# Cross-attention, gated feed-forward with two Strassen-style hidden layers, and a residual add

A Trainium2 kernel in Tile, and a series of changes to it. Each change is traced through the code, then its result is given.

The kernel computes attention for eight batches, then, per tile of two batches, a gated projection, two hidden layers of seven block products each, and an output projection added to the attention result. Work is first collected in a `Plan`: each entry names an engine, a weight and the keys it reads and writes, and `issue` then emits the entries by a list-scheduling model that takes the ready entry of highest `rank` on each engine. Tile derives the semaphores from the order in which instructions are emitted, so a reader is safe only if its writer was emitted earlier. SBUF holds `const` and `keep` throughout the planned part, `early` and later `later` on the right side, and `h1p` and later `last` beside them; hidden results of the first three tiles are spilled to DRAM. A check that every weight equals its sign decides whether a general fp32 path runs afterwards.

## The inputs

The reference program's inputs, by name, type and shape:

~~~text
x: float32 [8, 256, 256]
ctx_1024: float32 [8, 120, 256]
L0_ffn_w1_w: float32 [1024, 256]
L0_ffn_w1_s: float32 [1024]
L0_ffn_w2_w: float32 [1024, 256]
L0_ffn_w2_s: float32 [1024]
L0_ffn_h1_w: float32 [1024, 1024]
L0_ffn_h1_s: float32 [1024]
L0_ffn_h2_w: float32 [1024, 1024]
L0_ffn_h2_s: float32 [1024]
L0_ffn_w3_w: float32 [256, 1024]
L0_ffn_w3_s: float32 [256]
~~~

## The kernel

This version passes the check below.

~~~python
from contextlib import ExitStack
import concourse.bass as bass
import concourse.tile as tile
from concourse import mybir
from concourse._compat import with_exitstack
from concourse.masks import make_identity
F32 = mybir.dt.float32
F32R = mybir.dt.float32r
BF16 = mybir.dt.bfloat16
I32 = mybir.dt.int32
AF = mybir.ActivationFunctionType
ALU = mybir.AluOpType
AX = mybir.AxisListType
PSUM = bass.MemoryType.PSUM
DRAM = bass.MemoryType.DRAM
P = 128
NB = 8
S = 256
D = 256
L = 120
NT = 4
N = 2 * S
EPS = 1e-5
GELU_C = 0.044715
GELU_S = 0.7978845608028654
NCH = 22
RING = 4
LAST = 2
FORCE_GENERAL = False
WEIGHT = {1: "11", 2: "12", 3: "s4", 4: "22", 5: "s1", 6: "s2", 7: "21"}
GROUP = {2: "a", 1: "b", 6: "b", 7: "b", 4: "b", 5: "c", 3: "c"}
BANKS = {"a": (0, 1), "c": (2, 3), "b": (4, 5)}
OPENS, CLOSES = (1, 5, 2), (2, 3, 4)
ORDER = (1, 5, 2, 6, 3, 7, 4)
ORDER_FIRST = (1, 2, 5, 6, 3, 7, 4)
ORDER_NEXT = (1, 5, 6, 3, 7, 2, 4)
class Plan:
    def __init__(self):
        self.ops, self.writer, self.readers, self.last = [], {}, {}, {}
    def add(self, engine, weight, emit, r=(), w=(), lag=0.2, early=0.0, chain=None):
        i, deps = len(self.ops), {}
        for k in r:
            if k in self.writer:
                deps[self.writer[k]] = True
            self.readers.setdefault(k, []).append(i)
        for k in w:
            if k in self.writer:
                deps[self.writer[k]] = True
            for j in self.readers.pop(k, ()):
                if j != i:
                    deps[j] = True
            self.writer[k] = i
        if chain is not None:
            if chain in self.last:
                deps.setdefault(self.last[chain], False)
            self.last[chain] = i
        self.ops.append((engine, weight, emit, deps, lag, early))
    def dma(self, engine, weight, emit, mb, r=(), w=(), chain=None):
        n = ("dma", len(self.ops))
        self.add(engine, weight, emit, r=r, w=list(w) + [n], chain=chain)
        self.add("DMA", mb / 0.4, lambda: None, r=list(r) + [n], w=w, lag=2.0,
                 chain=chain and chain + " landed")
    def issue(self, reorder=True):
        ops, n = self.ops, len(self.ops)
        if not reorder:
            for op in ops:
                op[2]()
            return
        users = [[] for _ in range(n)]
        for i, op in enumerate(ops):
            for d, waits in op[3].items():
                users[d].append((i, waits))
        rank = [0.0] * n
        for i in reversed(range(n)):
            tail = max((rank[u] + (ops[i][4] if waits else 0) for u, waits in users[i]), default=0)
            rank[i] = tail + ops[i][1] + ops[i][5]
        missing = [len(op[3]) for op in ops]
        ready = [0.0] * n
        free, avail, order = {}, {}, []
        for i in range(n):
            avail.setdefault(ops[i][0], [])
            free.setdefault(ops[i][0], 0.0)
            if not missing[i]:
                avail[ops[i][0]].append(i)
        while len(order) < n:
            at, engine = min(
                (max(free[e], min(ready[i] for i in c)), e) for e, c in avail.items() if c
            )
            i = max((j for j in avail[engine] if ready[j] <= at), key=lambda j: (rank[j], -j))
            avail[engine].remove(i)
            order.append((at, i))
            free[engine] = end = at + ops[i][1]
            for u, waits in users[i]:
                ready[u] = max(ready[u], end + (ops[i][4] if waits else 0))
                missing[u] -= 1
                if not missing[u]:
                    avail[ops[u][0]].append(u)
        self.order = order
        for _, i in order:
            ops[i][2]()
act = lambda n, ptr=0: 0.17 + 0.09 * ptr + n / 1200
dve = lambda n: 0.16 + n / 960
PE = 0.119
@with_exitstack
def xattn_ffn_kernel(ctx: ExitStack, tc: tile.TileContext, x, ctx_b, wall, scal, s3, out):
    nc = tc.nc
    const = ctx.enter_context(tc.tile_pool(name="const", bufs=1))
    ident = const.tile([P, P], F32, name="ident")
    eps_exp = const.tile([P, 2], F32, name="eps_exp")
    ones = const.tile([P, 1], F32, name="ones")
    sc = const.tile([P, 32], F32, name="sc")
    sc_half = const.tile([P, 8], F32, name="sc_half")
    sc_glu = const.tile([P, 8], F32, name="sc_glu")
    s3b = const.tile([P, D], F32, name="s3b")
    bad = const.tile([P, 1024], BF16, name="bad")
    flag = const.tile([1, 1], I32, name="flag")
    class Attention:
        def __init__(self, pool, n):
            new = lambda name, shape: [pool.tile(shape, F32, name=f"{name}{i}") for i in range(n)]
            self.xb, self.cb = new("xb", [P, 2, D]), new("cb", [P, 2 * L + D])
            self.xn, self.xnT = new("xn", [P, 2, D]), new("xnT", [P, 2, S])
            self.e, self.q = new("ge", [L, S]), new("gq", [L, S])
            self.st, self.mv = new("ln_st", [P, 2, 6]), new("ln_mv", [P, 2, 2])
            self.ve, self.rs = new("ln_ve", [P, 2]), new("ln_rs", [P, 2])
        def load(self, plan, b, i, pieces):
            xv = x[b * S : (b + 1) * S, :].rearrange("(j p) d -> p j d", p=P)
            def load_x(js):
                nc.sync.dma_start(self.xb[i][:, js, :], xv[:, js, :])
            for js in pieces:
                plan.dma("SP", 0.45, lambda js=js: load_x(js), 0.128 * (js.stop - js.start),
                         w=[("xb", i, j) for j in range(js.start, js.stop)])
            plan.dma("SP", 0.45, lambda: nc.sync.dma_start(self.cb[i], ctx_b[b]), 0.25,
                     w=[("cb", i)])
        def run(self, plan, i, js, bank, bank_key, x1, x1_key, finish, early):
            blocks = range(js.start, js.stop)
            nj = len(blocks)
            n = nj * P
            cols = slice(js.start * P, js.stop * P)
            keys = lambda name: [(name, i, j) for j in blocks]
            xb, xn = self.xb[i][:, js, :], self.xn[i][:, js, :]
            cT = self.cb[i][:, : 2 * L].rearrange("p (k l) -> p k l", k=2)
            cN = self.cb[i][:L, 2 * L :]
            xnT, e, q = self.xnT[i][:, :, cols], self.e[i][:, cols], self.q[i][:, cols]
            st, mv = self.st[i][:, js, :], self.mv[i][:, js, :]
            ve, rs = self.ve[i][:, js], self.rs[i][:, js]
            halves = bank[:, : 2 * n].rearrange("p (k c) -> p k c", k=2)
            g = bank[:L, :n]
            y = bank[:, : nj * D].rearrange("p (j d) -> p j d", d=D)
            add = plan.add
            def layernorm(src, src_keys, name):
                def stats():
                    for j in range(nj):
                        nc.vector.bn_stats(st[:, j, :], src[:, j, :])
                def aggregate():
                    for j in range(nj):
                        nc.vector.bn_aggr(mv[:, j, :], st[:, j, :])
                    nc.vector.tensor_scalar_add(ve, mv[:, :, 1], EPS)
                def root():
                    nc.gpsimd.tensor_tensor(rs, ve, eps_exp[:, :nj], op=ALU.pow)
                def norm():
                    for j in range(nj):
                        nc.vector.tensor_scalar(
                            xn[:, j, :], src[:, j, :], mv[:, j, 0:1], rs[:, j : j + 1],
                            op0=ALU.subtract, op1=ALU.mult)
                add("DVE", 0.42 * nj, stats, src_keys, keys("st"))
                add("DVE", 0.17 * nj + 0.15, aggregate, keys("st"), keys("mv"))
                add("POOL", 0.45 + 0.3 * nj, root, keys("mv"), keys("rs") + keys(name))
                add("DVE", 0.42 * nj, norm, src_keys + keys("mv") + keys("rs"), keys("xn"))
            def transposes():
                for j in range(nj):
                    for k in range(2):
                        nc.tensor.transpose(
                            halves[:, k, j * P : (j + 1) * P], xn[:, j, k * P : (k + 1) * P], ident)
            def scores():
                for k in range(2):
                    nc.tensor.matmul(g, lhsT=cT[:, k, :], rhs=xnT[:, k, :],
                                     start=(k == 0), stop=(k == 1))
            def values():
                for j in range(nj):
                    nc.tensor.matmul(y[:, j, :], lhsT=e[:, j * P : (j + 1) * P], rhs=cN,
                                     start=True, stop=True)
            layernorm(xb, keys("xb"), "first")
            add("PE", 0.22 * nj, transposes, keys("xn"), [bank_key])
            add("ACT", act(2 * n), lambda: nc.scalar.copy(xnT, halves), [bank_key], keys("xnT"))
            add("PE", 0.43 * nj, scores, keys("xnT") + [("cb", i)], [bank_key])
            add("ACT", act(n), lambda: nc.scalar.activation(e, g, AF.Square), [bank_key], keys("e"))
            add("DVE", dve(n), lambda: nc.vector.scalar_tensor_tensor(
                q, e, 1.0 / GELU_C, g, op0=ALU.add, op1=ALU.mult), [bank_key] + keys("e"), keys("q"))
            add("ACT", act(n), lambda: nc.scalar.activation(q, q, AF.Tanh, scale=GELU_S * GELU_C),
                [], keys("q"))
            add("DVE", dve(n), lambda: nc.vector.scalar_tensor_tensor(
                e, q, 1.0, e, op0=ALU.add, op1=ALU.mult), keys("q"), keys("e"))
            add("PE", 0.43 * nj, values, keys("e") + [("cb", i)], [bank_key])
            add("DVE", dve(2 * n), lambda: nc.vector.scalar_tensor_tensor(
                x1, y, 0.5, xb, op0=ALU.mult, op1=ALU.add), [bank_key] + keys("xb"), x1_key)
            layernorm(x1, x1_key, "second")
            add("PE", 0.22 * nj, transposes, keys("xn"), [bank_key])
            finish(halves, bank_key, n, early)
    def finish_rows(o, po, x1):
        nc.vector.tensor_mul(o, po, s3b)
        nc.vector.tensor_add(o, o, x1)
    with ExitStack() as es, ExitStack() as wide:
        open_pool = lambda stack, name, **kw: stack.enter_context(
            tc.tile_pool(name=name, bufs=1, **kw))
        keep = open_pool(es, "keep")
        psum = open_pool(es, "psum", space=PSUM)
        dram = open_pool(es, "spill", space=DRAM)
        es.enter_context(tc.manual_schedule())
        mm = [psum.tile([P, N], F32, name=f"mm{i}") for i in range(6)]
        pa = [psum.tile([P, N], F32, name=f"pa{i}") for i in range(2)]
        hi = [keep.tile([P, 4, S], F32R, name=f"hi{i}") for i in range(RING)]
        lo = [keep.tile([P, 4, S], F32R, name=f"lo{i}") for i in range(RING)]
        half = {n: keep.tile([P, 4, N], F32, name=n) for n in ("hb0", "hb1", "hc0", "hc1")}
        p1 = keep.tile([P, 4, S], F32, name="p1")
        u2 = keep.tile([P, 4, S], F32, name="u2")
        p5 = keep.tile([P, 4, S], F32, name="p5")
        w32 = [keep.tile([P, 1024], F32, name=f"w32_{i}") for i in range(2)]
        d = [keep.tile([P, 1024], BF16, name=f"d{i}") for i in range(2)]
        x1 = keep.tile([P, 4, D], F32, name="x1")
        spill = dram.tile([NT, 2, P, 4 * N], F32, name="spill")
        first = es.enter_context(ExitStack())
        h1p = open_pool(first, "h1p")
        h1 = {n: h1p.tile([P, 4, 4, P], F32R, name=f"h1_{n}")
              for n in ("11", "12", "21", "22", "s1", "s2", "s4")}
        early_pool = open_pool(wide, "early", side="right")
        w12 = early_pool.tile([P, 4, 1024], F32R, name="w12")
        xT = [early_pool.tile([P, 2, N], F32R, name=f"xT{i}") for i in range(2)]
        att = Attention(early_pool, 3)
        later = {}
        plan = Plan()
        add = plan.add
        def block_rows(layer, name):
            r, c = int(name[0]) - 1, int(name[1]) - 1
            return wall[4 + 8 * layer + 4 * r :][:4, :, c * 512 : (c + 1) * 512].rearrange(
                "m p f -> p m f")
        def add_dma(mb, into, src, r, w, chain="weights"):
            plan.dma("POOL", 0.8, lambda: nc.gpsimd.dma_start(into(), src(), accum_op=ALU.add),
                     2 * mb, r=r, w=w, chain=chain)
        def load_layer(layer, blocks, order, gate):
            keys = lambda n: [("h", layer, n, m) for m in range(4)]
            view = lambda n: lambda: blocks()[n].rearrange("p m k c -> p m (k c)")
            def load(into, name):
                plan.dma("POOL", 0.8, lambda: nc.gpsimd.dma_start(
                    view(into)(), block_rows(layer, name)), 1.05, r=gate, w=keys(into), chain="weights")
            def negate(into, src):
                add("ACT", act(2048), lambda: nc.scalar.activation(
                    view(into)(), view(src)().bitcast(F32), AF.Copy, scale=-1.0),
                    r=keys(src), w=keys(into))
            def plus(into, name):
                add_dma(1.05, view(into), lambda: block_rows(layer, name), [], keys(into))
            for name in order:
                if name == "s1":
                    load("s1", "21")
                    plus("s1", "22")
                elif name == "s2":
                    negate("s2", "11")
                    add_dma(1.05, view("s2"), lambda: view("s1")().bitcast(F32), keys("s1"), keys("s2"))
                elif name == "s4":
                    negate("s4", "s2")
                    plus("s4", "12")
                elif name == "s3":
                    load("21", "21")
                    negate("21", "21")
                    plus("21", "11")
                else:
                    load(name, name)
        def check_weight(c):
            i = c % 2
            plan.dma("SP", 0.45, lambda: nc.sync.dma_start(w32[i], wall[c]), 0.52, w=[("w32", i)])
            add("ACT", act(1024), lambda: nc.scalar.activation(d[i], w32[i], AF.Sign, scale=-1.0),
                r=[("w32", i)], w=[("d", i)])
            add_dma(0.52, lambda: d[i], lambda: w32[i], [("w32", i)], [("d", i)], None)
            add("DVE", 0.16 + 512 / 960, lambda: nc.vector.tensor_tensor(
                bad, bad, d[i], op=ALU.logical_or), r=[("d", i)], w=["bad"])
        def attention(b, pieces, banks, early):
            t, c, i = b // 2, b % 2, b % 3
            att.load(plan, b, i, pieces)
            for js, (bank, key) in zip(pieces, banks):
                cols = slice(c * S + js.start * P, c * S + js.stop * P)
                xkey = [("xT", c, j) for j in range(js.start, js.stop)]
                def finish(p, bank_key, n, early, cols=cols, xkey=xkey):
                    hi, lo = (v[:, :, cols] for v in xT)
                    add("ACT", act(2 * n), lambda: nc.scalar.copy(hi, p), r=[bank_key], w=xkey)
                    add("DVE", dve(2 * n), lambda: nc.vector.tensor_sub(lo, p, hi.bitcast(F32)),
                        r=[bank_key], w=xkey, early=early)
                kept = t == LAST
                x1v = x1[:, 2 * c + js.start : 2 * c + js.stop, :] if kept else att.xb[i][:, js, :]
                x1_keys = [("x1", 2 * c + j) if kept else ("xb", i, j) for j in range(js.start, js.stop)]
                att.run(plan, i, js, bank, key, x1v, x1_keys, finish, early)
                if not kept:
                    plan.dma("SP", 0.45, lambda js=js, x1v=x1v: nc.sync.dma_start(
                        out[b * S : (b + 1) * S, :].rearrange("(j p) d -> p j d", p=P)[:, js, :], x1v),
                        0.13 * (js.stop - js.start), r=x1_keys,
                        w=[("out", 2 * b + j) for j in range(js.start, js.stop)])
        def gated(names, c=None):
            cs = (0, 1) if c is None else (c,)
            n, cols = len(cs) * S, slice(cs[0] * S, (cs[-1] + 1) * S)
            def products(m, sides):
                for side in range(2):
                    for i in range(2):
                        for k in range(2):
                            first = i == 0 and k == 0
                            nc.tensor.matmul(
                                sides[side],
                                lhsT=w12[:, m // 2, (((m % 2) * 2 + side) * 2 + k) * P :][:, :P],
                                rhs=xT[i][:, k, cols],
                                start=first and (c is None or side == 0),
                                stop=i == 1 and k == 1 and (c is None or side == 1),
                                skip_group_check=True)
            for m in range(8):
                if c is None:
                    banks = BANKS["cba"[m % 3]]
                    sides = [mm[i] for i in banks]
                else:
                    banks = (m % 4,) * 2
                    sides = [mm[m % 4][:, i * n : (i + 1) * n] for i in range(2)]
                b0, b1 = sides
                o = half[names[m // 4]][:, m % 4, cols]
                okey = [(names[m // 4], m % 4, c) for c in cs]
                add("PE", 8 * PE * n / S, lambda m=m, sides=sides: products(m, sides),
                    r=[("w12", m // 2)] + [("xT", c, j) for c in cs for j in range(2)],
                    w=[("mm", i) for i in set(banks)], chain="main", lag=0.3)
                add("ACT", act(n, 1), lambda o=o, b0=b0, m=m: nc.scalar.activation(
                    o, b0, AF.Tanh, scale=sc_half[:, m : m + 1]), r=[("mm", banks[0]), "scales"], w=okey)
                add("DVE", dve(n), lambda o=o, b0=b0: nc.vector.scalar_tensor_tensor(
                    o, o, 1.0, b0, op0=ALU.add, op1=ALU.mult), r=[("mm", banks[0])], w=okey)
                add("DVE", dve(n) + 0.06, lambda o=o, b1=b1, m=m: nc.vector.scalar_tensor_tensor(
                    o, o, sc_glu[:, m : m + 1], b1, op0=ALU.mult, op1=ALU.mult),
                    r=[("mm", banks[1]), "scales"], w=okey)
        slots = {"main": 0, "out": 0}
        def quarter(name, c, ms=slice(0, 4)):
            return lambda: half[name][:, ms, c * S : (c + 1) * S]
        def quarter_keys(name, c):
            return [(name, m, c) for m in range(4)]
        def operand(name, c, ring="main", pieces=(slice(0, 4),)):
            i = slots[ring] % RING if ring == "main" else RING + slots[ring] % 2
            slots[ring] += 1
            for ms in pieces:
                n = (ms.stop - ms.start) * S
                keys = [(name, m, c) for m in range(ms.start, ms.stop)]
                parts = lambda kind: [(kind, i, m) for m in range(ms.start, ms.stop)]
                src = quarter(name, c, ms)
                views = lambda ms=ms: (hi[i][:, ms], lo[i][:, ms])
                def top(src=src, views=views):
                    nc.scalar.copy(views()[0], src())
                def rest(src=src, views=views):
                    h, l = views()
                    nc.vector.tensor_sub(l, src(), h.bitcast(F32))
                add("ACT", act(n), top, r=keys + (["last"] if ring == "out" else []), w=parts("hi"))
                add("DVE", dve(n), rest,
                    r=keys + parts("hi"), w=parts("lo"))
            return i
        def operand_keys(i, ms=range(4)):
            return [(kind, i, m) for kind in ("hi", "lo") for m in ms]
        def hidden(layer, blocks, src, dst, order, banks=BANKS, before={}):
            def combine(into, a, b):
                keys = quarter_keys(*a) + quarter_keys(*b)
                add("DVE", dve(1024), lambda: nc.vector.tensor_tensor(
                    quarter(*into)(), quarter(*a)(), quarter(*b)(), op=ALU.subtract),
                    r=keys, w=quarter_keys(*into))
            b11, b12, b21, b22 = (src[0], 0), (src[0], 1), (src[1], 0), (src[1], 1)
            make = {5: (b11, b12, b11), 6: (b11, b22, b11), 7: (b12, b22, b12), 4: (b21, b21, b11)}
            where = {1: b11, 2: b21, 3: b22, 5: b11, 6: b11, 7: b12, 4: b21}
            flat = lambda tile, b: tile[:, 2 * b : 2 * b + 2, :]
            bank2 = lambda i: mm[i].rearrange("p (m c) -> p m c", m=2)
            def product(p, slot, b):
                w, bank = blocks()[WEIGHT[p]], mm[banks[GROUP[p]][b]]
                for part in (hi[slot], lo[slot]):
                    for m in range(2):
                        for k in range(4):
                            nc.tensor.matmul(
                                bank[:, m * S : (m + 1) * S], lhsT=w[:, 2 * b + m, k, :],
                                rhs=part[:, k, :],
                                start=(p in OPENS and part is hi[slot] and m == 0 and k == 0),
                                stop=(p in CLOSES and part is lo[slot] and m == 1 and k == 3),
                                skip_group_check=True)
            def gelu(name, m, c, src):
                col = 16 + 8 * layer + 4 * (name == dst[1]) + m
                o = lambda: half[name][:, m, c * S : (c + 1) * S]
                return lambda: nc.scalar.activation(
                    o(), o() if src is None else src, AF.Gelu, scale=sc[:, col : col + 1])
            def after(p, b):
                i = banks[GROUP[p]][b]
                key, ms = ("mm", i), (2 * b, 2 * b + 1)
                r, c = {2: (0, 0), 3: (0, 1), 4: (1, 0), 7: (1, 1)}.get(p, (0, 0))
                keys = [(dst[r], m, c) for m in ms]
                if p in (1, 5, 6):
                    name, to = {1: ("p1", p1), 5: ("p5", p5), 6: ("u2", u2)}[p]
                    add("ACT", act(512), lambda: nc.scalar.copy(flat(to, b), bank2(i)),
                        r=[key], w=[(name, b)])
                    return
                if p != 4:
                    name, to = {2: ("p1", p1), 7: ("p5", p5), 3: ("u2", u2)}[p]
                    add("DVE", dve(512), lambda: nc.vector.tensor_tensor(
                        half[dst[r]][:, 2 * b : 2 * b + 2, c * S : (c + 1) * S],
                        flat(to, b), bank2(i), op=ALU.add), r=[key, (name, b)], w=keys)
                for m in ms:
                    src_m = mm[i][:, (m % 2) * S :][:, :S] if p == 4 else None
                    add("ACT", act(S, 1), gelu(dst[r], m, c, src_m),
                        r=[key, "sc"] if p == 4 else ["sc"], w=[(dst[r], m, c)])
            for p in order:
                before.get(p, lambda: None)()
                if p in make:
                    combine(*make[p])
                slot = operand(*where[p])
                for b in range(2):
                    add("PE", 16 * PE, lambda p=p, slot=slot, b=b: product(p, slot, b),
                        r=operand_keys(slot) +
                          [("h", layer, WEIGHT[p], 2 * b + m) for m in range(2)],
                        w=[("mm", banks[GROUP[p]][b])], chain="main", lag=0.3)
                    after(p, b)
        def output(t, src, pieces=(slice(0, 4),)):
            for c in (1, 0):
                slot = [operand(src[0], c, ring="out"), operand(src[1], c, ring="out", pieces=pieces)]
                def products(j, r, ks, slot=slot):
                    for part in (hi[slot[r]], lo[slot[r]]):
                        for k in ks:
                            nc.tensor.matmul(
                                pa[j][:, :D], lhsT=part[:, k, j * P : (j + 1) * P],
                                rhs=later["w3"][:, r, k * D : (k + 1) * D],
                                start=(r == 0 and k == 0 and part is hi[slot[0]]),
                                stop=(r == 1 and k == 3 and part is lo[slot[1]]))
                for r, ks in [(0, slice(0, 4))] + [(1, ks) for ks in pieces]:
                    ks = range(ks.start, ks.stop)
                    for j in range(2):
                        add("PE", 2 * len(ks) * PE,
                            lambda j=j, r=r, ks=ks, products=products: products(j, r, ks),
                            r=operand_keys(slot[r], ks) + ["w3"], w=[("pa", j)], chain="out", lag=0.3)
                for j in range(2):
                    blk, i = 4 * t + 2 * c + j, (2 * c + j) % 2
                    rows = out[blk * P : (blk + 1) * P, :]
                    if t == LAST:
                        add("DVE", 2 * dve(256), lambda j=j, i=i, c=c: finish_rows(
                            later["o"][i], pa[j][:, :D], x1[:, 2 * c + j, :]),
                            r=[("pa", j), ("x1", 2 * c + j), "s3b"], w=[("o", i)])
                        plan.dma("SP", 0.45, lambda rows=rows, i=i: nc.sync.dma_start(
                            rows, later["o"][i]), 0.13, r=[("o", i)])
                    else:
                        add("DVE", dve(256), lambda j=j, i=i: nc.vector.tensor_mul(
                            later["o"][i], pa[j][:, :D], s3b),
                            r=[("pa", j), "s3b"], w=[("o", i)])
                        add_dma(0.13, lambda rows=rows: rows, lambda i=i: later["o"][i],
                                [("o", i)], [("out", blk)], None)
        make_identity(nc, ident)
        nc.scalar.preload_act_table(AF.Gelu)
        nc.vector.memset(eps_exp, -0.5)
        nc.vector.memset(ones, 1.0)
        nc.vector.memset(bad, 0.0)
        one, both = (slice(0, 1), slice(1, 2)), (slice(0, 2),)
        bank = lambda kind, i: ({"mm": mm, "pa": pa}[kind][i], (kind, i))
        plan.dma("SP", 0.4, lambda: nc.sync.dma_start(sc, scal), 0.016, w=["sc"])
        attention(0, one, (bank("mm", 0), bank("mm", 1)), 20.0)
        attention(1, both, (bank("pa", 0),), 10.0)
        plan.dma("SP", 0.4, lambda: nc.sync.dma_start(s3b, s3.partition_broadcast(P)), 0.13, w=["s3b"])
        landed = [("first", 0, 0)]
        def load_w12(c):
            nc.gpsimd.dma_start(w12[:, c : c + 2, :], wall[c : c + 2].rearrange("c p f -> p c f"))
        for c in (0, 2):
            plan.dma("POOL", 0.8, lambda c=c: load_w12(c), 1.05, r=landed,
                     w=[("w12", c), ("w12", c + 1)], chain="weights")
        def scales():
            nc.vector.tensor_scalar_mul(sc_half, sc[:, 0:8], 0.5)
            nc.vector.tensor_mul(sc_glu, sc_half, sc[:, 8:16])
        add("DVE", 0.4, scales, r=["sc"], w=["scales"])
        load_layer(0, lambda: h1, ("11", "12", "s1", "s2", "s4", "s3", "22"), landed)
        def open_later():
            wide.close()
            pool2 = open_pool(es, "later", side="right", reuse_waits="tile")
            later["h2"] = {n: pool2.tile([P, 4, 4, P], F32R, name=f"h2_{n}")
                           for n in ("11", "12", "21", "22", "s1", "s2", "s4")}
            later["w3"] = pool2.tile([P, 2, 1024], F32R, name="w3")
        def open_last():
            first.close()
            pool3 = open_pool(es, "last", reuse_waits="tile")
            half["hd0"] = pool3.tile([P, 4, N], F32, name="hd0")
            half["hd1"] = pool3.tile([P, 4, N], F32, name="hd1")
            later["o"] = [pool3.tile([P, D], F32, name=f"o{i}") for i in range(2)]
            for i in (RING, RING + 1):
                hi.append(pool3.tile([P, 4, S], F32R, name=f"hi{i}"))
                lo.append(pool3.tile([P, 4, S], F32R, name=f"lo{i}"))
        x_h, y_h, z_h = ("hc0", "hc1"), ("hb0", "hb1"), ("hd0", "hd1")
        def next_attention(t):
            for b in (2 * t + 2, 2 * t + 3):
                attention(b, both, (bank("pa", b % 2),), 6.0)
        def second_half():
            gated(y_h, 1)
            next_attention(0)
        for t in range(NT):
            gated(y_h, 0 if t == 0 else None)
            if 0 < t < NT - 1:
                next_attention(t)
            elif t:
                add("POOL", 0.0, open_later, w=[("xT", c, j) for c in range(2) for j in range(2)] +
                    [("w12", c) for c in range(4)] + ["later"])
                load_layer(1, lambda: later["h2"], ("11", "s1", "s2", "s4", "s3", "12", "22"), ["later"])
                plan.dma("POOL", 0.8, lambda: nc.gpsimd.dma_start(
                    later["w3"], wall[20:22].rearrange("c p f -> p c f")), 1.05, r=["later"], w=["w3"])
            if t == 0:
                hidden(0, lambda: h1, y_h, x_h, ORDER_FIRST, before={2: second_half})
            else:
                hidden(0, lambda: h1, y_h, x_h, ORDER)
            if t == 1:
                for c in range(NCH):
                    check_weight(c)
            if t + 1 < NT:
                for r in range(2):
                    plan.dma("SP", 0.45, lambda t=t, r=r: nc.sync.dma_start(
                        spill[t, r], half[x_h[r]].rearrange("p m c -> p (m c)")), 1.05,
                        r=[(x_h[r], m, c) for m in range(4) for c in range(2)], w=[("spill", t, r)])
        add("POOL", 0.0, open_last, w=[("h", 0, n, m) for n in ("11", "12", "21", "22", "s1", "s2", "s4")
                                       for m in range(4)] + ["last"])
        def reload(t, names):
            for r in range(2):
                plan.dma("SP", 0.45, lambda r=r: nc.sync.dma_start(
                    half[names[r]].rearrange("p m c -> p (m c)"), spill[t, r]), 1.05,
                    r=[("spill", t, r), "last"], w=[(names[r], m, c) for m in range(4) for c in range(2)])
        reload(0, z_h)
        hidden(1, lambda: later["h2"], x_h, y_h, ORDER_NEXT,
               dict(BANKS, a=BANKS["b"], b=BANKS["a"]))
        output(3, y_h)
        reload(1, y_h)
        hidden(1, lambda: later["h2"], z_h, x_h, ORDER)
        output(0, x_h)
        reload(2, x_h)
        hidden(1, lambda: later["h2"], y_h, z_h, ORDER)
        output(1, z_h)
        def count():
            tot = const.tile([P, 1], F32, name="tot")
            nc.vector.tensor_reduce(tot, bad, axis=AX.X, op=ALU.max)
            nc.vector.tensor_scalar(tot, tot, 0.0, None, op0=ALU.not_equal)
            later["tot"] = tot
        add("DVE", 1.4, count, r=["bad"], w=["tot"], early=15.0)
        add("PE", 0.2, lambda: nc.tensor.matmul(
            pa[0][0:1, 0:1], lhsT=later["tot"], rhs=ones, start=True, stop=True), r=["tot"], w=[("pa", 0)])
        add("DVE", 0.2, lambda: nc.vector.tensor_copy(flag, pa[0][0:1, 0:1]), r=[("pa", 0)])
        hidden(1, lambda: later["h2"], x_h, y_h, ORDER)
        output(2, y_h, (slice(0, 2), slice(2, 4)))
        plan.issue()
    inexact = nc.values_load(flag[0:1, 0:1])
    with tc.If(inexact == 0 if FORCE_GENERAL else inexact != 0):
        with ExitStack() as es:
            wpool = es.enter_context(tc.tile_pool(name="gw", bufs=1))
            gbuf = es.enter_context(tc.tile_pool(name="gbuf", bufs=1))
            acts = es.enter_context(tc.tile_pool(name="gacts", bufs=2))
            work = es.enter_context(tc.tile_pool(name="gwork", bufs=2))
            ppa = es.enter_context(tc.tile_pool(name="gppa", bufs=1, space=PSUM))
            pmm = es.enter_context(tc.tile_pool(name="gpmm", bufs=4, space=PSUM))
            pout = es.enter_context(tc.tile_pool(name="gpout", bufs=2, space=PSUM))
            wg = []
            for c in range(NCH):
                w = wpool.tile([P, 1024], F32, tag=f"g{c}", name=f"g{c}")
                nc.sync.dma_start(w, wall[c])
                wg.append(w)
            att = Attention(gbuf, 1)
            xT = gbuf.tile([P, 2, S], F32, name="xTg")
            x1 = gbuf.tile([P, 2, D], F32, name="x1g")
            bank = ppa.tile([P, N], F32, name="gpa")
            for b in range(NB):
                plan = Plan()
                att.load(plan, b, 0, (slice(0, 2),))
                att.run(plan, 0, slice(0, 2), bank, "pa", x1, ["x1"],
                        lambda p, key, n, early: plan.add("ACT", 0.6, lambda: nc.scalar.copy(xT, p)), 0.0)
                plan.issue(reorder=False)
                h = []
                for m in range(8):
                    ps = []
                    for side in range(2):
                        p = pmm.tile([P, S], F32, tag="mm", name="mmg")
                        for k in range(2):
                            nc.tensor.matmul(
                                p, lhsT=wg[m // 2][:, (((m % 2) * 2 + side) * 2 + k) * P :][:, :P],
                                rhs=xT[:, k, :], start=(k == 0), stop=(k == 1))
                        ps.append(p)
                    o = acts.tile([P, S], F32, tag=f"h{m}", name=f"h{m}")
                    nc.scalar.activation(o, ps[0], AF.Tanh, scale=sc_half[:, m : m + 1])
                    nc.vector.scalar_tensor_tensor(o, o, 1.0, ps[0], op0=ALU.add, op1=ALU.mult)
                    nc.vector.scalar_tensor_tensor(
                        o, o, sc_glu[:, m : m + 1], ps[1], op0=ALU.mult, op1=ALU.mult)
                    h.append(o)
                for layer in range(2):
                    g = []
                    for m in range(8):
                        p = pmm.tile([P, S], F32, tag="mm", name="mmg")
                        for k in range(8):
                            nc.tensor.matmul(p, lhsT=wg[4 + 8 * layer + m][:, k * P : (k + 1) * P],
                                             rhs=h[k], start=(k == 0), stop=(k == 7))
                        o = acts.tile([P, S], F32, tag=f"h{m}", name=f"h{m}")
                        col = 16 + 8 * layer + m
                        nc.scalar.activation(o, p, AF.Gelu, scale=sc[:, col : col + 1])
                        g.append(o)
                    h = g
                for j in range(2):
                    po = pout.tile([P, D], F32, tag="po", name="pog")
                    for k in range(8):
                        nc.tensor.matmul(
                            po, lhsT=h[k][:, j * P : (j + 1) * P],
                            rhs=wg[20 + k // 4][:, (k % 4) * D : (k % 4 + 1) * D],
                            start=(k == 0), stop=(k == 7))
                    o = work.tile([P, D], F32, tag="o", name="og")
                    finish_rows(o, po, x1[:, j, :])
                    nc.sync.dma_start(out[(2 * b + j) * P :][:P, :], o)
def kernel(**inputs):
    import numpy as np
    import concourse.bacc as bacc
    from concourse.bass_utils import run_bass_kernel_spmd
    a = {k: np.asarray(v) for k, v in inputs.items()}
    w = lambda n: a[f"L0_ffn_{n}"]
    lay = lambda y: y.reshape(y.shape[0] // P, P, -1, P).transpose(0, 3, 2, 1)
    w12 = np.stack([lay(w("w1_w")), lay(w("w2_w"))], axis=2)
    w12 = w12.reshape(4, 2, P, 512).transpose(0, 2, 1, 3).reshape(4, P, 1024)
    h1 = lay(w("h1_w")).reshape(8, P, 1024)
    h2 = lay(w("h2_w")).reshape(8, P, 1024)
    w3 = w("w3_w").T.reshape(2, 4, P, D).transpose(0, 2, 1, 3).reshape(2, P, 1024)
    wall = np.concatenate([w12, h1, h2, w3], axis=0)
    col = lambda n: w(n).reshape(8, P).T
    scal = np.concatenate([col("w1_s"), col("w2_s"), col("h1_s"), col("h2_s")], axis=1)
    c = a["ctx_1024"]
    ctxT = c.transpose(0, 2, 1).reshape(NB, 2, P, L).transpose(0, 2, 1, 3).reshape(NB, P, 2 * L)
    ctxN = np.pad(c, ((0, 0), (0, P - L), (0, 0)))
    arrays = {
        "x_d": a["x"].reshape(NB * S, D),
        "ctx_d": np.concatenate([ctxT, ctxN], axis=2),
        "wall_d": wall,
        "scal_d": scal,
        "s3_d": w("w3_s"),
    }
    arrays = {k: np.ascontiguousarray(v) for k, v in arrays.items()}
    nc = bacc.Bacc("TRN2", target_bir_lowering=False, num_devices=1, dynamic_dma_scratch_size=4096)
    args = [
        nc.dram_tensor(k, v.shape, mybir.dt.from_np(v.dtype), kind="ExternalInput").ap()
        for k, v in arrays.items()
    ]
    o = nc.dram_tensor("out_d", (NB * S, D), F32, kind="ExternalOutput").ap()
    with tile.TileContext(nc) as tc:
        xattn_ffn_kernel(tc, *args, o)
    r = run_bass_kernel_spmd(nc, [arrays], core_ids=[0])
    return r.results[0]["out_d"].reshape(NB, S, D)
~~~

## The check

Each version is built for the chip and then run in the instruction-level simulator with its race detector on. The run must end, and the outputs must be finite and agree with the reference within bounds. A version can fail by a data race (a PSUM bank conflict among them), a semaphore race, a deadlock, NaN or inf, wrong values, a read of memory that it has not written, or a refusal by the build. The simulator fills memory that was never written with NaN and refuses most reads of bytes that still belong to an earlier tile. Tile gives a tile its slot at its first write; tiles of one tag take their slots in the order in which the code first writes them, while other ready work may be reordered; a deadlock over slots is found when the kernel is built.

## Change 1, to the kernel above

~~~diff
--- before.py
+++ after.py
@@ -321,7 +321,7 @@
                     r=[("w12", m // 2)] + [("xT", c, j) for c in cs for j in range(2)],
                     w=[("mm", i) for i in set(banks)], chain="main", lag=0.3)
                 add("ACT", act(n, 1), lambda o=o, b0=b0, m=m: nc.scalar.activation(
-                    o, b0, AF.Tanh, scale=sc_half[:, m : m + 1]), r=[("mm", banks[0]), "scales"], w=okey)
+                    o, b0, AF.Tanh, scale=sc_half[:, m : m + 1]), r=[("mm", banks[0])], w=okey)
                 add("DVE", dve(n), lambda o=o, b0=b0: nc.vector.scalar_tensor_tensor(
                     o, o, 1.0, b0, op0=ALU.add, op1=ALU.mult), r=[("mm", banks[0])], w=okey)
                 add("DVE", dve(n) + 0.06, lambda o=o, b1=b1, m=m: nc.vector.scalar_tensor_tensor(
~~~

The change drops the "scales" key from the reads declared for the Tanh activation in gated. Two things are to be checked: whether scales() is still emitted before the first Tanh that reads sc_half, and whether the entry that reads sc_glu still gives scales() a reader that ranks it early among the DVE work.

`issue` emits, on each engine, the ready entry of highest `rank`. The first Tanh waits for `gated`'s first product, which reads `("xT", 0, 0)` and `("xT", 0, 1)`, so for all of attention 0; those weights and lags sum past 16 in model time. The load of `sc` is ready from 0. Even behind all seven x and context loads of attentions 0 to 2 it starts on SP at 3.15 and on DMA at 4.7, and with lag 2.0 `scales` is ready by 6.8.

Near 7.0 DVE finishes attention 1's `aggregate`. Attention 0 then waits for transposes, copy, scores and Square until past 8.3, and attention 1 waits for `root` until past 8.4. DVE takes `scales` in that gap, about 9 before the first Tanh.

The `sc_glu` entry still has `r=[("mm", banks[1]), "scales"]`. Behind it lies the remaining main chain of products, so `scales` outranks attention 2's layernorm, and the load of `sc` outranks those of `s3b` and `check_weight`. Tile therefore sees `sc_half` written first and makes the Tanh wait.

Verdict: it passes the check.

Result: the version passed the check.

## Change 2, on top of change 1

~~~diff
--- before.py
+++ after.py
@@ -326,7 +326,7 @@
                     o, o, 1.0, b0, op0=ALU.add, op1=ALU.mult), r=[("mm", banks[0])], w=okey)
                 add("DVE", dve(n) + 0.06, lambda o=o, b1=b1, m=m: nc.vector.scalar_tensor_tensor(
                     o, o, sc_glu[:, m : m + 1], b1, op0=ALU.mult, op1=ALU.mult),
-                    r=[("mm", banks[1]), "scales"], w=okey)
+                    r=[("mm", banks[1])], w=okey)
         slots = {"main": 0, "out": 0}
         def quarter(name, c, ms=slice(0, 4)):
             return lambda: half[name][:, ms, c * S : (c + 1) * S]
@@ -397,7 +397,7 @@
                 for m in ms:
                     src_m = mm[i][:, (m % 2) * S :][:, :S] if p == 4 else None
                     add("ACT", act(S, 1), gelu(dst[r], m, c, src_m),
-                        r=[key, "sc"] if p == 4 else ["sc"], w=[(dst[r], m, c)])
+                        r=[key] if p == 4 else [], w=[(dst[r], m, c)])
             for p in order:
                 before.get(p, lambda: None)()
                 if p in make:
~~~

The change removes the remaining "scales" key in gated and the "sc" key from the Gelu activations in hidden. Two things are to be checked: whether the load of sc is emitted before every instruction that reads sc, and whether scales(), with no declared reader, is emitted before the first reads of sc_half and sc_glu.

Only `scales` now declares a read of "sc", and nothing declares a read of "scales". The SP entry of the load ranks 0.4 + 0.2 + 0.04 + 2.0 + 0.4, about 3, below the ten other loads ready at the start. SP runs out of those near 4.5 and emits it, long before any Gelu. The reads of `sc` itself are in order.

`scales` also needs the load's DMA entry, whose rank is 2.44. The model's one DMA engine takes higher ranks first: from 4.7 two `w32` loads of 1.3, from 7.3 two `w12` loads of 2.6, from 12.6 the loads "11", "12" and "21" of 2.6 each, until 20.4. Two accumulations onto `d` of 2.6 are by then also waiting. So `sc` starts no earlier than 25.6, and `scales` is ready past 27.

Attention 0, favoured by its `early` of 20.0, sums to about 16.5 up to the first product, and with waits the first Tanh falls near 20. It is emitted with `scale=sc_half[:, m : m + 1]` before `scales` writes `sc_half`. The `sc_glu` read has the same fault but follows the Tanh through `okey`, so the unwritten `sc_half` is read first.

Verdict: it reads memory that it has not written, or goes out of bounds.

Result: the version read memory that it had not written, or went out of bounds.

~~~text
RuntimeError: Attempt to read data for sbuf tensor sc_half_62 (id: 10) accessed memory that's uninitialized
~~~

## Change 3, on top of change 1

~~~diff
--- before.py
+++ after.py
@@ -397,7 +397,7 @@
                 for m in ms:
                     src_m = mm[i][:, (m % 2) * S :][:, :S] if p == 4 else None
                     add("ACT", act(S, 1), gelu(dst[r], m, c, src_m),
-                        r=[key, "sc"] if p == 4 else ["sc"], w=[(dst[r], m, c)])
+                        r=[key] if p == 4 else [], w=[(dst[r], m, c)])
             for p in order:
                 before.get(p, lambda: None)()
                 if p in make:
~~~

The change removes the "sc" key from the reads declared for the Gelu activations in hidden. Two things are to be checked: whether the load of sc is emitted before the first Gelu that reads its columns, and whether scales() is emitted before the first Tanh that reads sc_half, with only the sc_glu entry declaring "scales".

The first Gelu belongs to product 2 of `hidden(0, ...)`. It writes `(dst[r], m, c)`, whose last writer is the DVE addition, and that reads `("mm", i)` from product 2. The product reads `operand_keys(slot)`, built from `(src[1], 0)`, which `gated` finished in the entry declaring `r=[("mm", banks[1]), "scales"]`. `scales` reads "sc". `issue` emits no entry while `missing` is above 0, so the chain puts the load of `sc` before that Gelu. Every other Gelu hangs on a product in the same way.

The `sc_glu` entry passes its long tail to `scales` and to the load of `sc`, which so outranks the `s3b` and `check_weight` loads. Even after seven x and context loads it starts on DMA at 4.7, and with lag 2.0 `scales` is ready by 6.8. Near 7.0 DVE has done attention 1's `aggregate`; attention 0 waits for Square until past 8.3 and attention 1 for `root` until past 8.4. DVE emits `scales` there. The first Tanh needs all of attention 0 and a product, past 16, so `sc_half` is written before it is read.

Verdict: it passes the check.

Result: the version passed the check.

## Change 4, on top of change 1

~~~diff
--- before.py
+++ after.py
@@ -326,7 +326,7 @@
                     o, o, 1.0, b0, op0=ALU.add, op1=ALU.mult), r=[("mm", banks[0])], w=okey)
                 add("DVE", dve(n) + 0.06, lambda o=o, b1=b1, m=m: nc.vector.scalar_tensor_tensor(
                     o, o, sc_glu[:, m : m + 1], b1, op0=ALU.mult, op1=ALU.mult),
-                    r=[("mm", banks[1]), "scales"], w=okey)
+                    r=[("mm", banks[1])], w=okey)
         slots = {"main": 0, "out": 0}
         def quarter(name, c, ms=slice(0, 4)):
             return lambda: half[name][:, ms, c * S : (c + 1) * S]
~~~

The change drops the "scales" key from the gated entry that multiplies by sc_glu, leaving that key without a reader. Two things are to be checked: whether scales(), ranked by its own weight alone, is emitted before the first reads of sc_half and sc_glu, and whether the "sc" reads in hidden keep the load of sc early on the SP queue.

With no reader, `scales` ranks 0.4, below every other DVE entry, so DVE emits it only when nothing else there is ready. Near 7.0 DVE ends attention 1's `aggregate` and takes attention 2's `stats`, 0.84 long, until 7.8. Attention 2's `aggregate` is then ready 0.2 later, attention 0's next entry waits for Square until past 8.3, and attention 1's `norm` waits for `root` until past 8.4. At 7.8 `scales` stands alone and is emitted, provided `sc` has landed. The first Tanh needs two layernorms, the attention products and `gated`'s first product, past 16. The `sc_glu` entry follows the Tanh through `okey`, so both scale tiles are written before they are read.

The Gelu entries of `hidden` still read "sc". Behind those of tile 0 lie the spill, further tiles and the layer-1 passes, so the load outranks `s3b` and `check_weight` on both SP and DMA. It follows the seven x and context loads: SP from 3.15 to 3.55, DMA at 4.7, lag 2.0, landed by 6.8, ahead of the gap at 7.8.

Verdict: it passes the check.

Result: the version passed the check.

## Change 5, to the kernel above

~~~diff
--- before.py
+++ after.py
@@ -216,7 +216,7 @@
         p5 = keep.tile([P, 4, S], F32, name="p5")
         w32 = [keep.tile([P, 1024], F32, name=f"w32_{i}") for i in range(2)]
         d = [keep.tile([P, 1024], BF16, name=f"d{i}") for i in range(2)]
-        x1 = keep.tile([P, 4, D], F32, name="x1")
+        x1 = keep.tile([P, 2 * NB, D], F32, name="x1")
         spill = dram.tile([NT, 2, P, 4 * N], F32, name="spill")
         first = es.enter_context(ExitStack())
         h1p = open_pool(first, "h1p")
~~~

The change enlarges x1 in the keep pool from 4 to 2 * NB blocks of D columns. Two things are to be checked: whether keep fits in SBUF beside every set of pools open with it, from h1p and early to later and last, and whether the writes and reads of x1 still address the same blocks.

Per partition, `keep` holds eight `hi` and `lo` tiles of 4 KiB, four `half` tiles of 8, `p1`, `u2` and `p5` of 4 each, two `w32` of 4 and two `d` of 2: 88 KiB. `x1` grows from 4 KiB to 16 × 256 × 4 bytes, 16 KiB, so `keep` is 104 KiB. `h1p` has seven tiles of 8 KiB, 56. `early` takes about 54 KiB and still fits. `later` has seven `h2` tiles of 8 KiB and `w3` of 8, 64 KiB.

`open_later` closes only `wide`. `h1p` closes in `open_last`, which writes every `("h", 0, n, m)` key and so waits for the layer-0 products of the last tile; those follow `gated` in chain "main". `later` thus opens beside `keep` and `h1p`: 104 + 56 + 64 = 224 KiB. The Trainium skill's SBUF page gives 224 KiB active per partition, and `const`, with `ident`, `s3b` and `bad`, and the 4096-byte DMA scratch must fit too. The build cannot place `later`.

The accesses to `x1` stay at blocks `2 * c + j`, 0 to 3, and are unharmed.

Verdict: the build refuses it.

Result: the version was refused by the build.

~~~text
ValueError: Not enough space for pool "later" with 64 kb per partition, max_allocated=0 in MemoryType.SB. There was 56.03125 kb per partition left
  Pool allocated at kernel.py:203
  line 635, in kernel: xattn_ffn_kernel(tc, *args, o)
~~~

## Change 6, on top of change 4

~~~diff
--- before.py
+++ after.py
@@ -25,7 +25,6 @@
 GELU_S = 0.7978845608028654
 NCH = 22
 RING = 4
-LAST = 2
 FORCE_GENERAL = False
 WEIGHT = {1: "11", 2: "12", 3: "s4", 4: "22", 5: "s1", 6: "s2", 7: "21"}
 GROUP = {2: "a", 1: "b", 6: "b", 7: "b", 4: "b", 5: "c", 3: "c"}
@@ -216,7 +215,7 @@
         p5 = keep.tile([P, 4, S], F32, name="p5")
         w32 = [keep.tile([P, 1024], F32, name=f"w32_{i}") for i in range(2)]
         d = [keep.tile([P, 1024], BF16, name=f"d{i}") for i in range(2)]
-        x1 = keep.tile([P, 4, D], F32, name="x1")
+        x1 = keep.tile([P, 2 * NB, D], F32, name="x1")
         spill = dram.tile([NT, 2, P, 4 * N], F32, name="spill")
         first = es.enter_context(ExitStack())
         h1p = open_pool(first, "h1p")
@@ -283,15 +282,9 @@
                     add("ACT", act(2 * n), lambda: nc.scalar.copy(hi, p), r=[bank_key], w=xkey)
                     add("DVE", dve(2 * n), lambda: nc.vector.tensor_sub(lo, p, hi.bitcast(F32)),
                         r=[bank_key], w=xkey, early=early)
-                kept = t == LAST
-                x1v = x1[:, 2 * c + js.start : 2 * c + js.stop, :] if kept else att.xb[i][:, js, :]
-                x1_keys = [("x1", 2 * c + j) if kept else ("xb", i, j) for j in range(js.start, js.stop)]
-                att.run(plan, i, js, bank, key, x1v, x1_keys, finish, early)
-                if not kept:
-                    plan.dma("SP", 0.45, lambda js=js, x1v=x1v: nc.sync.dma_start(
-                        out[b * S : (b + 1) * S, :].rearrange("(j p) d -> p j d", p=P)[:, js, :], x1v),
-                        0.13 * (js.stop - js.start), r=x1_keys,
-                        w=[("out", 2 * b + j) for j in range(js.start, js.stop)])
+                x1v = x1[:, 2 * b + js.start : 2 * b + js.stop, :]
+                att.run(plan, i, js, bank, key, x1v,
+                        [("x1", 2 * b + j) for j in range(js.start, js.stop)], finish, early)
         def gated(names, c=None):
             cs = (0, 1) if c is None else (c,)
             n, cols = len(cs) * S, slice(cs[0] * S, (cs[-1] + 1) * S)
@@ -397,7 +390,7 @@
                 for m in ms:
                     src_m = mm[i][:, (m % 2) * S :][:, :S] if p == 4 else None
                     add("ACT", act(S, 1), gelu(dst[r], m, c, src_m),
-                        r=[key, "sc"] if p == 4 else ["sc"], w=[(dst[r], m, c)])
+                        r=[key] if p == 4 else [], w=[(dst[r], m, c)])
             for p in order:
                 before.get(p, lambda: None)()
                 if p in make:
@@ -427,20 +420,12 @@
                             lambda j=j, r=r, ks=ks, products=products: products(j, r, ks),
                             r=operand_keys(slot[r], ks) + ["w3"], w=[("pa", j)], chain="out", lag=0.3)
                 for j in range(2):
-                    blk, i = 4 * t + 2 * c + j, (2 * c + j) % 2
-                    rows = out[blk * P : (blk + 1) * P, :]
-                    if t == LAST:
-                        add("DVE", 2 * dve(256), lambda j=j, i=i, c=c: finish_rows(
-                            later["o"][i], pa[j][:, :D], x1[:, 2 * c + j, :]),
-                            r=[("pa", j), ("x1", 2 * c + j), "s3b"], w=[("o", i)])
-                        plan.dma("SP", 0.45, lambda rows=rows, i=i: nc.sync.dma_start(
-                            rows, later["o"][i]), 0.13, r=[("o", i)])
-                    else:
-                        add("DVE", dve(256), lambda j=j, i=i: nc.vector.tensor_mul(
-                            later["o"][i], pa[j][:, :D], s3b),
-                            r=[("pa", j), "s3b"], w=[("o", i)])
-                        add_dma(0.13, lambda rows=rows: rows, lambda i=i: later["o"][i],
-                                [("o", i)], [("out", blk)], None)
+                    blk = 4 * t + 2 * c + j
+                    add("DVE", 2 * dve(256), lambda j=j, blk=blk: finish_rows(
+                        later["o"][blk % 2], pa[j][:, :D], x1[:, blk, :]),
+                        r=[("pa", j), ("x1", blk), "s3b"], w=[("o", blk % 2)])
+                    plan.dma("SP", 0.45, lambda blk=blk: nc.sync.dma_start(
+                        out[blk * P : (blk + 1) * P, :], later["o"][blk % 2]), 0.13, r=[("o", blk % 2)])
         make_identity(nc, ident)
         nc.scalar.preload_act_table(AF.Gelu)
         nc.vector.memset(eps_exp, -0.5)
~~~

The change keeps all attention results in an enlarged x1, adds them in finish_rows for every tile, and drops the "sc" key from the Gelu reads. Two things are to be checked: whether keep with the larger x1 fits in SBUF beside the other open pools, and whether the load of sc and scales() are emitted before the first reads of sc, sc_half and sc_glu.

`x1` becomes `[P, 2 * NB, D]`, 16 × 256 × 4 bytes or 16 KiB per partition. The rest of `keep` is 88 KiB: 32 in `hi` and `lo`, 32 in `half`, 12 in `p1`, `u2` and `p5`, 8 in `w32`, 4 in `d`. That makes 104. `open_later` closes `wide` and then opens `later` with seven 8 KiB tiles and `w3`, 64 KiB. `h1p`, 56 KiB, is still open, because `open_last` waits for the readers of all `("h", 0, n, m)` keys. The sum is 224 KiB, all that the Trainium skill's SBUF page lists as active in a partition, and `const` and the 4096 bytes of DMA scratch come on top. The pool `later` does not fit and the build stops.

The scale loads carry a second fault. In the version it starts from the Gelu entries declared a read of "sc"; now only `scales` itself does, and nothing declares a read of "scales". No declared key places `scales` before the Tanh that reads `sc_half`. That matters only once instructions execute, whereas the build already refuses the pool, so the pool is met first.

Verdict: the build refuses it.

Result: the version was refused by the build.

~~~text
ValueError: Not enough space for pool "later" with 64 kb per partition, max_allocated=0 in MemoryType.SB. There was 56.03125 kb per partition left
  Pool allocated at kernel.py:202
  line 620, in kernel: xattn_ffn_kernel(tc, *args, o)
~~~

## Change 7, to the kernel above

~~~diff
--- before.py
+++ after.py
@@ -326,7 +326,7 @@
                     o, o, 1.0, b0, op0=ALU.add, op1=ALU.mult), r=[("mm", banks[0])], w=okey)
                 add("DVE", dve(n) + 0.06, lambda o=o, b1=b1, m=m: nc.vector.scalar_tensor_tensor(
                     o, o, sc_glu[:, m : m + 1], b1, op0=ALU.mult, op1=ALU.mult),
-                    r=[("mm", banks[1]), "scales"], w=okey)
+                    r=[("mm", banks[1])], w=okey)
         slots = {"main": 0, "out": 0}
         def quarter(name, c, ms=slice(0, 4)):
             return lambda: half[name][:, ms, c * S : (c + 1) * S]
@@ -397,7 +397,7 @@
                 for m in ms:
                     src_m = mm[i][:, (m % 2) * S :][:, :S] if p == 4 else None
                     add("ACT", act(S, 1), gelu(dst[r], m, c, src_m),
-                        r=[key, "sc"] if p == 4 else ["sc"], w=[(dst[r], m, c)])
+                        r=[key] if p == 4 else [], w=[(dst[r], m, c)])
             for p in order:
                 before.get(p, lambda: None)()
                 if p in make:
~~~

The change drops the "scales" key from the sc_glu multiplication in gated and the "sc" key from the Gelu activations in hidden. Two things are to be checked: whether the Tanh entry's "scales" read places scales() before every read of sc_glu, and whether the load of sc is emitted before the first Gelu that reads it.

The Tanh entry declares `r=[("mm", banks[0]), "scales"], w=okey`. The next two DVE entries for the same `m` also have `w=okey`, and `Plan.add` makes each depend on the key's last writer through `deps[self.writer[k]] = True`. For every `m` and `c` the order is therefore `scales`, Tanh, the first multiplication, then the one with `sc_glu[:, m : m + 1]`. `issue` emits an entry only when its `missing` count has reached 0, so `scales` precedes every read of `sc_half` and `sc_glu` whatever the ranks are.

`scales` itself has `r=["sc"]`, and the last writer of "sc" is the load's DMA entry, which depends on its SP entry. A Gelu of `hidden` depends on a product, either by `key` for product 4 or through the DVE addition that last wrote `(dst[r], m, c)`. In layer 0 the product reads operands split from `gated`'s results, each of which follows a Tanh. The first Gelu, after product 2, so stands behind Tanh, `scales` and the load of `sc`; layer 1 takes its operands from what those Gelus produced.

Verdict: it passes the check.

Result: the version passed the check.
